# Pool arithmetic moved onto tensor_tensor with constant tiles, and spare instructions placed after semaphore waits in the attention mask and the inner feed-forward loop

A Trainium2 kernel in raw Bass, reviewed for correctness before it was run.

## The reference

~~~python
import numpy as np
import jax
import jax.numpy as jnp
def _softmax(x, axis=-1):
    return jax.nn.softmax(x, axis=axis)
def _gelu(x):
    return jax.nn.gelu(x, approximate=True)
def _silu(x):
    return jax.nn.silu(x)
def _sigmoid(x):
    return jax.nn.sigmoid(x)
def _layernorm(x, axis=-1, eps=1e-05):
    m = jnp.mean(x, axis=axis, keepdims=True)
    v = jnp.var(x, axis=axis, keepdims=True)
    return (x - m) / jnp.sqrt(v + eps)
def _scatter_add(tgt, idx, src, axis=0):
    return tgt.at[idx].add(src)
def _segment_sum(src, seg, n):
    return jax.ops.segment_sum(src, seg, n)
kernel_name = 'mk_macaron_d1_jaxref_r8_70bdfe'
def setup_inputs(seed: int=0):
    np.random.seed(seed)
    _w = jnp.asarray
    def _L0_attn_setup():
        import jax, jax.numpy as jnp
        import numpy as np
        import math
        D_MODEL = 128
        N_HEADS = 16
        D_K = D_MODEL // N_HEADS
        D_FF = 512
        ROPE_THETA = 10000.0
        EPS = 1e-05
        def _rms_norm(x, w):
            rms = jnp.sqrt(EPS + jnp.mean(x * x, axis=-1, keepdims=True))
            return x / rms * w
        def _rope_tables(seq_len):
            pos = jnp.arange(seq_len, dtype=jnp.float32)
            k = jnp.arange(D_K) // 2
            angles = pos[:, None] / jnp.power(ROPE_THETA, 2.0 * k.astype(jnp.float32) / D_K)
            cos = jnp.cos(angles)
            sin = jnp.sin(angles)
            idx = jnp.arange(D_K)
            even = idx % 2 == 0
            sin = sin * jnp.where(even, -1.0, 1.0)
            pair_swaps = idx + jnp.where(even, 1, -1)
            return (cos, sin, pair_swaps)
        def _apply_rope(t, cos, sin, pair_swaps):
            return t * cos + t[..., pair_swaps] * sin
        key = jax.random.key(seed)
        ks = jax.random.split(key, 10)
        B, S = (4, 256)
        s = 0.02
        return {'x': jax.random.normal(ks[0], (B, S, D_MODEL), dtype=jnp.float32), 'wq': jax.random.normal(ks[1], (D_MODEL, D_MODEL), dtype=jnp.float32) * s, 'wk': jax.random.normal(ks[2], (D_MODEL, D_MODEL), dtype=jnp.float32) * s, 'wv': jax.random.normal(ks[3], (D_MODEL, D_MODEL), dtype=jnp.float32) * s, 'wo': jax.random.normal(ks[4], (D_MODEL, D_MODEL), dtype=jnp.float32) * s, 'norm1_w': jnp.ones((D_MODEL,), dtype=jnp.float32), 'norm2_w': jnp.ones((D_MODEL,), dtype=jnp.float32), 'w1': jax.random.normal(ks[5], (D_FF, D_MODEL), dtype=jnp.float32) * s, 'w2': jax.random.normal(ks[6], (D_MODEL, D_FF), dtype=jnp.float32) * s, 'w3': jax.random.normal(ks[7], (D_FF, D_MODEL), dtype=jnp.float32) * s}
    _L0_attn_in = _L0_attn_setup()
    def _L0_ffn_setup():
        import jax, jax.numpy as jnp
        import numpy as np
        D_IN, D_HID = (128, 512)
        def _ternary(key, shape):
            return jax.random.randint(key, shape, -1, 2).astype(jnp.float32)
        def _tlin(x, w, s):
            return jnp.einsum('bsi,oi->bso', x, w) * s
        key = jax.random.key(seed)
        ks = jax.random.split(key, 12)
        inv = lambda fan: 1.0 / np.sqrt(fan).astype(np.float32)
        return {'x': jax.random.normal(ks[0], (4, 256, D_IN), dtype=jnp.float32), 'w1_w': _ternary(ks[1], (D_HID, D_IN)), 'w1_s': jax.random.uniform(ks[2], (D_HID,), dtype=jnp.float32) * inv(D_IN), 'w2_w': _ternary(ks[3], (D_HID, D_IN)), 'w2_s': jax.random.uniform(ks[4], (D_HID,), dtype=jnp.float32) * inv(D_IN), 'h1_w': _ternary(ks[5], (D_HID, D_HID)), 'h1_s': jax.random.uniform(ks[6], (D_HID,), dtype=jnp.float32) * inv(D_HID), 'h2_w': _ternary(ks[7], (D_HID, D_HID)), 'h2_s': jax.random.uniform(ks[8], (D_HID,), dtype=jnp.float32) * inv(D_HID), 'w3_w': _ternary(ks[9], (D_IN, D_HID)), 'w3_s': jax.random.uniform(ks[10], (D_IN,), dtype=jnp.float32) * inv(D_HID)}
    _L0_ffn_in = _L0_ffn_setup()
    _d = {'L0_attn_x': _L0_attn_in['x'], 'L0_attn_wq': _L0_attn_in['wq'], 'L0_attn_wk': _L0_attn_in['wk'], 'L0_attn_wv': _L0_attn_in['wv'], 'L0_attn_wo': _L0_attn_in['wo'], 'L0_attn_norm1_w': _L0_attn_in['norm1_w'], 'L0_attn_norm2_w': _L0_attn_in['norm2_w'], 'L0_attn_w1': _L0_attn_in['w1'], 'L0_attn_w2': _L0_attn_in['w2'], 'L0_attn_w3': _L0_attn_in['w3'], 'L0_ffn_w1_w': _L0_ffn_in['w1_w'], 'L0_ffn_w1_s': _L0_ffn_in['w1_s'], 'L0_ffn_w2_w': _L0_ffn_in['w2_w'], 'L0_ffn_w2_s': _L0_ffn_in['w2_s'], 'L0_ffn_h1_w': _L0_ffn_in['h1_w'], 'L0_ffn_h1_s': _L0_ffn_in['h1_s'], 'L0_ffn_h2_w': _L0_ffn_in['h2_w'], 'L0_ffn_h2_s': _L0_ffn_in['h2_s'], 'L0_ffn_w3_w': _L0_ffn_in['w3_w'], 'L0_ffn_w3_s': _L0_ffn_in['w3_s']}
    _x0 = _d['L0_attn_x']
    _d['L0_attn_x'] = jax.random.normal(jax.random.fold_in(jax.random.key(seed), 1), (8, 512, 128), dtype=_x0.dtype)
    del _x0
    return _d
def reference(L0_attn_x, L0_attn_wq, L0_attn_wk, L0_attn_wv, L0_attn_wo, L0_attn_norm1_w, L0_attn_norm2_w, L0_attn_w1, L0_attn_w2, L0_attn_w3, L0_ffn_w1_w, L0_ffn_w1_s, L0_ffn_w2_w, L0_ffn_w2_s, L0_ffn_h1_w, L0_ffn_h1_s, L0_ffn_h2_w, L0_ffn_h2_s, L0_ffn_w3_w, L0_ffn_w3_s):
    def _L0_attn_ref(x, wq, wk, wv, wo, norm1_w, norm2_w, w1, w2, w3):
        import jax, jax.numpy as jnp
        import numpy as np
        import math
        D_MODEL = 128
        N_HEADS = 16
        D_K = D_MODEL // N_HEADS
        D_FF = 512
        ROPE_THETA = 10000.0
        EPS = 1e-05
        def _rms_norm(x, w):
            rms = jnp.sqrt(EPS + jnp.mean(x * x, axis=-1, keepdims=True))
            return x / rms * w
        def _rope_tables(seq_len):
            pos = jnp.arange(seq_len, dtype=jnp.float32)
            k = jnp.arange(D_K) // 2
            angles = pos[:, None] / jnp.power(ROPE_THETA, 2.0 * k.astype(jnp.float32) / D_K)
            cos = jnp.cos(angles)
            sin = jnp.sin(angles)
            idx = jnp.arange(D_K)
            even = idx % 2 == 0
            sin = sin * jnp.where(even, -1.0, 1.0)
            pair_swaps = idx + jnp.where(even, 1, -1)
            return (cos, sin, pair_swaps)
        def _apply_rope(t, cos, sin, pair_swaps):
            return t * cos + t[..., pair_swaps] * sin
        B, S, _ = x.shape
        h = _rms_norm(x, norm1_w)
        q = h @ wq.T
        k = h @ wk.T
        v = h @ wv.T
        def split_heads(t):
            return t.reshape(B, S, N_HEADS, D_K).transpose(0, 2, 1, 3)
        q, k, v = (split_heads(q), split_heads(k), split_heads(v))
        cos, sin, pair_swaps = _rope_tables(S)
        q = _apply_rope(q, cos, sin, pair_swaps)
        k = _apply_rope(k, cos, sin, pair_swaps)
        scores = jnp.einsum('bhqd,bhkd->bhqk', q, k) / math.sqrt(D_K)
        causal = jnp.tril(jnp.ones((S, S), dtype=bool))
        scores = jnp.where(causal, scores, -jnp.inf)
        probs = jax.nn.softmax(scores, axis=-1)
        ctx = jnp.einsum('bhqk,bhkd->bhqd', probs, v)
        ctx = ctx.transpose(0, 2, 1, 3).reshape(B, S, D_MODEL)
        attn_out = ctx @ wo.T
        y = x + attn_out
        h2 = _rms_norm(y, norm2_w)
        p1 = h2 @ w1.T
        p1 = p1 * jax.nn.sigmoid(p1)
        ff = p1 * (h2 @ w3.T) @ w2.T
        return y + ff
    def _L0_ffn_ref(x, w1_w, w1_s, w2_w, w2_s, h1_w, h1_s, h2_w, h2_s, w3_w, w3_s):
        import jax, jax.numpy as jnp
        import numpy as np
        D_IN, D_HID = (128, 512)
        def _ternary(key, shape):
            return jax.random.randint(key, shape, -1, 2).astype(jnp.float32)
        def _tlin(x, w, s):
            return jnp.einsum('bsi,oi->bso', x, w) * s
        h = jax.nn.silu(_tlin(x, w1_w, w1_s)) * _tlin(x, w2_w, w2_s)
        h = jax.nn.gelu(_tlin(h, h1_w, h1_s), approximate=False)
        h = jax.nn.gelu(_tlin(h, h2_w, h2_s), approximate=False)
        return _tlin(h, w3_w, w3_s)
    x = L0_attn_x
    x = x + 0.5 * _L0_ffn_ref(_layernorm(x, axis=-1), L0_ffn_w1_w, L0_ffn_w1_s, L0_ffn_w2_w, L0_ffn_w2_s, L0_ffn_h1_w, L0_ffn_h1_s, L0_ffn_h2_w, L0_ffn_h2_s, L0_ffn_w3_w, L0_ffn_w3_s)
    x = x + _L0_attn_ref(_layernorm(x, axis=-1), L0_attn_wq, L0_attn_wk, L0_attn_wv, L0_attn_wo, L0_attn_norm1_w, L0_attn_norm2_w, L0_attn_w1, L0_attn_w2, L0_attn_w3)
    x = x + 0.5 * _L0_ffn_ref(_layernorm(x, axis=-1), L0_ffn_w1_w, L0_ffn_w1_s, L0_ffn_w2_w, L0_ffn_w2_s, L0_ffn_h1_w, L0_ffn_h1_s, L0_ffn_h2_w, L0_ffn_h2_s, L0_ffn_w3_w, L0_ffn_w3_s)
    return x
_drawn_inputs = setup_inputs
def setup_inputs(seed=0):
    import zlib
    import numpy as np
    out = dict(_drawn_inputs(seed))
    spreads = {'L0_attn_norm1_w': (1.0, 0.2), 'L0_attn_norm2_w': (1.0, 0.2)}
    factors = {}
    for name, (base, spread) in spreads.items():
        noise = np.random.default_rng([zlib.crc32(name.encode()), seed]).standard_normal(out[name].shape)
        drawn = base * np.exp(spread * noise) if base else spread * noise
        out[name] = jnp.asarray(drawn.astype(out[name].dtype))
    for name, factor in factors.items():
        out[name] = (out[name] * factor).astype(out[name].dtype)
    return out
~~~

## The kernel before

This version passed the check below.

Parts that the change does not touch are left out, as marked.

~~~python
from contextlib import ExitStack
import concourse.bass as bass
from concourse import mybir
F32 = mybir.dt.float32
F32R = mybir.dt.float32r
BF16 = mybir.dt.bfloat16
I32 = mybir.dt.int32
ALU = mybir.AluOpType
ACT = mybir.ActivationFunctionType
AX_X = mybir.AxisListType.X
P = 128
B, S, D = 8, 512, 128
NT = S // P
HID = 512
KC = HID // P
NH, DK = 16, 8
HG = 4
NG = NH // HG
EPS = 1e-5
SCALE = DK ** -0.5
MASKED = -1e30
HI, LO = 0, 1
EXACT_W = [(HI, HI), (HI, LO)]
ALL4 = [(HI, HI), (LO, HI), (LO, LO), (HI, LO)]
SPLIT3 = [(HI, HI), (LO, HI), (HI, LO)]
NE = 96
NPART = 3
M_ROW = NPART * NPART * DK
class BankPlan:
# ... lines 30 to 36 left out
    def filled(self, it, name):
        return it * self.n + (self.index[name] + 1)
    def read(self, it, name):
        i = self.index[name]
        who = self.uses[i][1]
        return it * self.per[who] + (self.per[who] + sum(r == who for _, r in self.uses[:i + 1]))
    def last_user(self, it, name):
        i = self.index[name] % len(self.banks)
        before = [k for k in range(self.index[name]) if k % len(self.banks) == i]
        if before:
            k = before[-1]
            return self.uses[k][1], self.read(it, self.uses[k][0])
        k = [k for k in range(self.n) if k % len(self.banks) == i][-1]
        who = self.uses[k][1]
# ... lines 51 to 61 left out
def inner_ffn_uses():
# ... lines 63 to 66 left out
    uses += [(("iy", j), "act") for j in range(2)]
    uses += [(("iyT", j), "dve") for j in range(2)]
    return uses
def product(pe, out, weights, data, chunks, parts):
# ... lines 71 to 74 left out
class Ffn:
    NSLOT = 4
    def __init__(self, nc, sb, sem, psum, constants, weights, plan, inner):
# ... lines 78 to 85 left out
        self.stats = sb("stats", [P, 2, NT, 6], F32)
        self.mv = sb("mv", [P, 2, NT, 2], F32)
        self.var = sb("var", [P, 2, NT], F32)
        self.rstd = sb("rstd", [P, 2, NT], F32)
        self.spare = sb("spare", [P, 4], F32)
        self.filled = sem("banks_filled")
        self.act_read, self.dve_read = sem("act_read"), sem("dve_read")
        self.hi_ready, self.lo_ready = sem("hi_ready"), sem("lo_ready")
        self.xn_ready, self.xT_hi = sem("xn_ready"), sem("xT_hi")
# ... lines 95 to 99 left out
    def read_sem(self, who):
        return self.act_read if who == "act" else self.dve_read
    def slot(self, layer, j, c):
        base = {"ia": 0, "a": self.first, "h1": self.first + 2 * KC, "h2": self.first + 4 * KC}[layer]
        return base + KC * j + c
    def bank(self, name):
        return self.psum[:, self.plan.bank(name), :]
    def norm_count(self, it, which, j):
        return (it * self.norms + which) * 2 + (j + 1)
    def pool_rstd(self, pool, it, which, j, mean_square):
        n = self.norm_count(it, which, j)
        pool.wait_ge(self.moments, n)
        steps = (n - 1) * 3
        if mean_square:
            self.nc.gpsimd.tensor_tensor(self.rstd[:, j], self.mv[:, j, :, 0], self.mv[:, j, :, 0],
                                         ALU.mult).then_inc(self.pool_step, 1)
            pool.wait_ge(self.pool_step, steps + 1)
            self.nc.gpsimd.tensor_tensor(self.var[:, j], self.mv[:, j, :, 1], self.rstd[:, j],
                                         ALU.add).then_inc(self.pool_step, 1)
            pool.wait_ge(self.pool_step, steps + 2)
            self.nc.gpsimd.tensor_scalar(self.var[:, j], self.var[:, j], EPS, None,
                                         ALU.add).then_inc(self.pool_step, 1)
        else:
            self.nc.gpsimd.tensor_scalar(self.var[:, j], self.mv[:, j, :, 1], EPS, None,
                                         ALU.add).then_inc(self.pool_step, 3)
        pool.wait_ge(self.pool_step, steps + 3)
        self.nc.gpsimd.tensor_tensor(self.rstd[:, j], self.var[:, j], self.w.minus_half[:, 0:NT],
                                     ALU.pow).then_inc(self.rstd_ready, 1)
    def dve_moments(self, dve, j, src):
        for i in range(NT):
            last = self.nc.vector.bn_stats(self.stats[:, j, i], src[:, i, :])
        last.then_inc(self.stats_ready, 1)
    def dve_aggregate(self, dve, j):
        for i in range(NT):
            last = self.nc.vector.bn_aggr(self.mv[:, j, i], self.stats[:, j, i])
        last.then_inc(self.moments, 1)
    def dve_normalise(self, dve, it, which, j, src, subtract_mean):
        n = self.norm_count(it, which, j)
        dve.wait_ge(self.rstd_ready, n)
        for i in range(NT):
            if subtract_mean:
                last = self.nc.vector.tensor_scalar(self.xn[:, j, i], src[:, i, :], self.mv[:, j, i, 0:1],
                                                    self.rstd[:, j, i:i + 1], ALU.subtract, ALU.mult)
            else:
# ... lines 144 to 146 left out
    def dve_split_xT(self, dve, it, which, j, name, weight):
# ... lines 148 to 150 left out
        if weight is None:
            self.nc.vector.tensor_copy(self.xT[:, j, HI], bank).then_inc(self.xT_hi, 1)
            dve.wait_ge(self.xT_hi, n)
            self.nc.vector.tensor_tensor(self.xT[:, j, LO], bank, self.xT[:, j, HI].bitcast(F32),
                                         ALU.subtract).then_inc(self.dve_read, 1)
        else:
            self.nc.vector.tensor_scalar(self.xT[:, j, HI], bank, weight, None,
                                         ALU.mult).then_inc(self.xT_hi, 1)
            dve.wait_ge(self.xT_hi, n)
            self.nc.vector.scalar_tensor_tensor(self.xT[:, j, LO], bank, weight, self.xT[:, j, HI].bitcast(F32),
                                                ALU.mult, ALU.subtract).then_inc(self.dve_read, 1)
    def pe_bank(self, pe, it, name):
        who, value = self.plan.last_user(it, name)
# ... lines 164 to 171 left out
    def pe_first(self, pe, it, j, tname, aname, uname, wa, wu, parts):
        pe.wait_ge(self.dve_read, self.plan.read(it, (tname, j)))
        for c in range(KC):
            for name, w in ((aname, wa), (uname, wu)):
# ... lines 176 to 197 left out
    def pe_transpose_out(self, pe, it, j, name, yname):
        bank = self.pe_bank(pe, it, (name, j))
        pe.wait_ge(self.act_read, self.plan.read(it, (yname, j)))
        for i in range(NT):
            last = pe.transpose(bank[:, i * P:(i + 1) * P], self.yT[:, j, i * P:(i + 1) * P], self.w.ident[:, :])
# ... lines 203 to 205 left out
    def act_first(self, act, it, j, aname, scale, dst):
        for c in range(KC + 1):
# ... lines 208 to 214 left out
            if c > 0:
                idx = self.slot(aname, j, c - 1)
                uname = "iu" if aname == "ia" else "u"
                act.wait_ge(self.dve_read, self.plan.read(it, (uname, j, c - 1)))
                act.activation(self.H[:, j, dst, c - 1, HI], self.hf[:, idx % self.NSLOT],
                               ACT.Copy).then_inc(self.hi_ready, 1)
# ... lines 221 to 233 left out
    def dve_first(self, dve, it, j, aname, uname, scale, dst):
        for c in range(KC + 1):
            if c < KC:
                idx = self.slot(aname, j, c)
                if idx >= self.NSLOT:
                    dve.wait_ge(self.lo_ready, it * self.per + idx - self.NSLOT + 1)
                dve.wait_ge(self.act_read, self.plan.read(it, (aname, j, c)))
                dve.wait_ge(self.filled, self.plan.filled(it, (uname, j, c)))
                slot = idx % self.NSLOT
                s = 1.0 if scale is None else scale[:, c:c + 1]
                self.nc.vector.scalar_tensor_tensor(self.hf[:, slot], self.bank((uname, j, c)), s, self.g[:, slot],
                                                    ALU.mult, ALU.mult).then_inc(self.dve_read, 1)
            if c > 0:
                idx = self.slot(aname, j, c - 1)
# ... lines 248 to 251 left out
    def dve_hidden(self, dve, it, j, layer, dst):
        for c in range(KC):
            idx = self.slot(layer, j, c)
            dve.wait_ge(self.act_read, self.plan.read(it, (layer, j, c)))
            self.nc.vector.tensor_tensor(self.H[:, j, dst, c, LO], self.g[:, idx % self.NSLOT],
                                         self.H[:, j, dst, c, HI].bitcast(F32),
                                         ALU.subtract).then_inc(self.lo_ready, 1)
    def dve_add(self, dve, it, j, name, x):
        dve.wait_ge(self.filled, self.plan.filled(it, (name, j)))
        self.nc.vector.tensor_tensor(x, x, self.bank((name, j)), ALU.add).then_inc(self.dve_read, 1)
    def pe_outer(self, pe, it, parts):
        w, which = self.fw, self.norms - 1
# ... lines 264 to 299 left out
RING = [4, 5, 6]
CTX_BANK = 7
UNITS = 5
NV = 16
EXT_DMAS = 2 * NPART * NPART + 1
class AttentionBuffers:
    def __init__(self, sb):
        self.wa = sb("wa", [P, 2, 4 * D], F32R)
        self.Y = sb("Y", [P, 2, NT, D], F32)
        self.hn = sb("hn", [P, NT, D], F32)
        self.hT = sb("hT", [P, 2, S], F32R)
        self.stats = sb("stats", [P, NT, 6], F32)
        self.mv = sb("mv", [P, NT, 2], F32)
        self.small = sb("small", [P, 4, NT], F32)
        self.rstd = sb("rstd", [P, NT], F32)
        self.both = sb("both", [P, NT], F32)
        self.cos_part = sb("cos_part", [P, 2, 2 * D], F32)
        self.sin_part = sb("sin_part", [P, 2, 2 * D], F32)
        self.qk = sb("qk", [P, NT, 2, DK, NH], F32)
        self.part = sb("part", [P, 2, NPART, S], BF16)
        self.rest = sb("rest", [P, 2, S], F32)
        self.ext = [[sb(f"{n}_ext{p}", [NE, NH, S], BF16) for n in ("q", "k")] for p in range(2)]
        self.V = [sb(f"V{p}", [P, NT, NH, NV], F32) for p in range(2)]
        self.neg_max = sb("neg_max", [P, 2, NT, HG], F32)
        self.neg_max2 = sb("neg_max2", [P, NT, 2, HG], BF16)
        self.max_rows = sb("max_rows", [2 * HG, S], BF16)
        self.PT = sb("PT", [P, 2, UNITS, 2 * S], F32)
        self.ctxs = sb("ctxs", [P, 2, S], F32)
        self.recip = sb("recip", [P, 2, NT, HG], F32)
        self.ctxn = sb("ctxn", [P, NT, NH, DK], F32)
        self.cT = sb("cT", [P, 2, S], F32R)
        self.aT = sb("aT", [P, S], F32)
        self.ident16 = sb("ident16", [P, P], BF16)
        self.mask16 = sb("mask16", [P, P], BF16)
        self.fill16 = sb("fill16", [P, 2, P], BF16)
        self.tab = sb("tab", [P, 2, NT, DK], F32)
class Attention:
    def __init__(self, nc, bufs, psum, w, x, y2, plan, sem, shared, first):
        self.nc, self.t, self.psum, self.w, self.x, self.y2, self.plan = nc, bufs, psum, w, x, y2, plan
        self.first = first
        self.ext_loaded, self.m_loaded = shared
        self.s_filled = sem("filled")
        self.s_act_read = sem("act_read")
        self.s_dve_read = sem("dve_read")
        self.s_stats_ready = sem("stats_ready")
        self.s_moments = sem("moments")
        self.s_pool_step = sem("pool_step")
        self.s_factors = sem("factors")
        self.s_hn_ready = sem("hn_ready")
        self.s_hT_hi = sem("hT_hi")
        self.s_rope_step = sem("rope_step")
        self.s_qk_hi = sem("qk_hi")
        self.s_parts_ready = sem("parts_ready")
        self.s_max_hi = sem("max_hi")
        self.s_max_ready = sem("max_ready")
# ... lines 355 to 365 left out
        who, value = self.plan.last_user(b, name)
        pe.wait_ge(self.s_act_read if who == "act" else self.s_dve_read, value)
        return self.bank(name)
    def dve_moments(self, dve, b, s):
        for i in range(NT):
            last = self.nc.vector.bn_stats(self.t.stats[:, i], self.x[:, s, i, :])
        last.then_inc(self.s_stats_ready, 1)
    def dve_aggregate(self, dve, b):
        for i in range(NT):
            last = self.nc.vector.bn_aggr(self.t.mv[:, i], self.t.stats[:, i])
        last.then_inc(self.s_moments, 1)
    def pool_factors(self, pool, b):
        t, g, n = self.t, self.nc.gpsimd, 6
        pool.wait_ge(self.s_moments, b + 1)
        var = t.mv[:, :, 1]
        g.tensor_scalar(t.small[:, 0], var, EPS, None, ALU.add).then_inc(self.s_pool_step, 1)
        pool.wait_ge(self.s_pool_step, b * n + 1)
        g.tensor_tensor(t.rstd[:, :], t.small[:, 0], self.w.minus_half[:, :], ALU.pow).then_inc(self.s_pool_step, 1)
        pool.wait_ge(self.s_pool_step, b * n + 2)
        g.tensor_tensor(t.small[:, 1], var, t.rstd[:, :], ALU.mult).then_inc(self.s_pool_step, 1)
        pool.wait_ge(self.s_pool_step, b * n + 3)
        g.tensor_tensor(t.small[:, 2], t.small[:, 1], t.rstd[:, :], ALU.mult).then_inc(self.s_pool_step, 1)
        pool.wait_ge(self.s_pool_step, b * n + 4)
        g.tensor_scalar(t.small[:, 1], t.small[:, 2], EPS, None, ALU.add).then_inc(self.s_pool_step, 1)
        pool.wait_ge(self.s_pool_step, b * n + 5)
        g.tensor_tensor(t.small[:, 3], t.small[:, 1], self.w.minus_half[:, :], ALU.pow).then_inc(self.s_pool_step, 1)
        pool.wait_ge(self.s_pool_step, b * n + 6)
        g.tensor_tensor(t.both[:, :], t.small[:, 3], t.rstd[:, :], ALU.mult).then_inc(self.s_factors, 1)
    def dve_normalise(self, dve, b, s, par):
        t = self.t
        dve.wait_ge(self.s_factors, b + 1)
        for i in range(NT):
            last = self.nc.vector.tensor_scalar(t.hn[:, i], self.x[:, s, i, :], t.mv[:, i, 0:1], t.both[:, i:i + 1],
                                                ALU.subtract, ALU.mult)
        last.then_inc(self.s_hn_ready, 1)
        for i in range(NT):
            self.nc.vector.tensor_scalar(t.Y[:, par, i], self.x[:, s, i, :], t.mv[:, i, 0:1], t.rstd[:, i:i + 1],
                                         ALU.subtract, ALU.mult)
    def pe_hT(self, pe, b):
# ... lines 405 to 416 left out
    def pe_qkv(self, pe, b):
        t = self.t
        pe.wait_ge(self.s_dve_read, self.plan.read(b, ("hT",)))
        for i in range(NT):
            bank = self.pe_bank(pe, b, ("qkv", i))
# ... lines 422 to 425 left out
    def dve_rope(self, dve, b, par):
        t, v = self.t, self.nc.vector
        for i in range(NT):
# ... lines 429 to 431 left out
            if i >= 2:
                dve.wait_ge(self.s_dve_read, self.plan.read(b, ("qkv", i - 2)))
            cos = t.tab[:, 0, i:i + 1, :].to_broadcast([P, 2 * NH, DK])
            v.tensor_tensor(t.cos_part[:, slot].rearrange("p (n d) -> p n d", d=DK), qk, cos, ALU.mult)
            sin = t.tab[:, 1, i:i + 1, :].to_broadcast([P, 2 * NH, DK]).rearrange("p n (d e) -> p n d e", e=2)
            swapped = t.sin_part[:, slot].rearrange("p (n d e) -> p n d e", d=DK // 2, e=2)
            v.tensor_tensor(swapped[:, :, :, ::-1],
# ... lines 439 to 441 left out
            v.tensor_tensor(t.qk[:, i].rearrange("p q d h -> p q h d"),
                            t.cos_part[:, slot].rearrange("p (q h d) -> p q h d", q=2, d=DK),
                            t.sin_part[:, slot].rearrange("p (q h d) -> p q h d", q=2, d=DK), ALU.add)
            v.tensor_copy(t.V[par][:, i, :, 0:DK],
                          bank[:, 2 * D:3 * D].rearrange("p (h d) -> p h d", d=DK)).then_inc(self.s_dve_read, 1)
    def pe_qkT(self, pe, b):
        for n in range(2):
            bank = self.pe_bank(pe, b, ("qkT", n))
            pe.wait_ge(self.s_dve_read, self.plan.read(b, ("qkv", NT - 1)))
            for i in range(NT):
                last = pe.transpose(bank[:, i * P:(i + 1) * P],
                                    self.t.qk[:, i, n].rearrange("p d h -> p (d h)"), self.w.ident[:, :])
            last.then_inc(self.s_filled, 1)
    def act_qkT(self, act, b, loads_before):
        for n in range(2):
            act.wait_ge(self.s_filled, self.plan.filled(b, ("qkT", n)))
            if loads_before is not None:
                act.wait_ge(self.ext_loaded, loads_before)
            act.activation(self.t.part[:, n, 0], self.bank(("qkT", n)), ACT.Copy).then_inc(self.s_qk_hi, 1)
    def dve_rest(self, dve, b):
        for n in range(2):
            dve.wait_ge(self.s_qk_hi, b * 2 + (n + 1))
            self.nc.vector.tensor_tensor(self.t.rest[:, n], self.bank(("qkT", n)), self.t.part[:, n, 0],
                                         ALU.subtract).then_inc(self.s_dve_read, 1)
    def pool_parts(self, pool, b):
        t, g = self.t, self.nc.gpsimd
        for n in range(2):
            pool.wait_ge(self.s_dve_read, self.plan.read(b, ("qkT", n)))
            g.tensor_copy(t.part[:, n, 1], t.rest[:, n]).then_inc(self.s_parts_ready, 1)
            pool.wait_ge(self.s_parts_ready, b * 4 + (2 * n + 1))
            g.tensor_tensor(t.part[:, n, 2], t.rest[:, n], t.part[:, n, 1],
                            ALU.subtract).then_inc(self.s_parts_ready, 1)
    def sp_ext(self, sp, b, par):
        t = self.t
        for n in range(2):
            sp.wait_ge(self.s_parts_ready, b * 4 + (2 * n + 2))
            for a in range(NPART):
                for c in range(NPART):
                    row = DK * (NPART * a + c)
                    part = t.part[:, n, c if n == 0 else a, :]
                    sp.dma_start(t.ext[par][n][row:row + DK, :, :], part).then_inc(self.ext_loaded, 16)
            if n == 0:
                sp.dma_start(t.ext[par][0][M_ROW:M_ROW + 2, :, :], t.fill16[:, 0, :]).then_inc(self.ext_loaded, 16)
    def pe_max(self, pe, b, g, par, loads):
# ... lines 486 to 507 left out
    def dve_max_parts(self, dve, b, g, slot):
        t, v = self.t, self.nc.vector
        n = b * NG + slot
        dve.wait_ge(self.s_dve_read, self.plan.read(b, ("max", g, max_units(g)[-1])))
        v.tensor_copy(t.neg_max2[:, :, 0], t.neg_max[:, g % 2]).then_inc(self.s_max_hi, 1)
        dve.wait_ge(self.s_max_hi, n + 1)
# ... lines 514 to 528 left out
    def sp_max(self, sp, b, g, par):
        sp.wait_ge(self.s_act_read, self.plan.read(b, ("mT", g)))
        for n in range(2):
            sp.dma_start(self.t.ext[par][0][M_ROW + n:M_ROW + n + 1, HG * g:HG * (g + 1), :],
# ... lines 533 to 546 left out
                last = pe.matmul(both[:, col:col + width], k_ext[:, HG * g + h, j * P:(j + 1) * P],
                                 q_ext[:, HG * g + h, j * P:S], start=True, stop=True)
            last.then_inc(self.s_scores, 1)
    def act_exp(self, act, b, g):
        t = self.t
        for u in range(UNITS):
            n = UNITS * g + u
            if u == 0:
                act.wait_ge(self.s_ctx, b * NG + (g + 3))
            act.wait_ge(self.s_scores, b * (NG * UNITS) + (n + 1))
            act.activation(t.PT[:, g % 2, u], self.psum[:, 2 * (n % 2):2 * (n % 2) + 2, :].rearrange("p n s -> p (n s)"),
                           ACT.Exp, scale=SCALE).then_inc(self.s_exps, 1)
    def pool_mask(self, pool, b, g):
        t = self.t
        pool.wait_ge(self.s_exps, b * (NG * UNITS) + (UNITS * (g + 1) + 2))
        heads = t.PT[:, g % 2, 0:HG, :]
        views = [heads[:, :, 0:P], heads[:, :, S:S + P], heads[:, :, S + 3 * P:],
                 t.PT[:, g % 2, HG, :].rearrange("p (h q) -> p h q", h=HG)[:, :, 0:P]]
        for v in views:
            self.nc.gpsimd.affine_select(out=v, in_=v, compare_op=ALU.is_ge, fill=0.0, base=0,
                                         pattern=[[0, HG], [1, P]], channel_multiplier=-1).then_inc(self.s_masks, 1)
    def pe_context(self, pe, b, g, par):
        t = self.t
        pe.wait_ge(self.s_masks, b * (NG * 4) + 4 * (g + 1))
        pe.wait_ge(self.s_ctx_read, b * NG + (g + 1))
        for j in range(NT):
            for h in range(HG):
                unit, col = {0: (h, 0), 1: (h, S), 3: (h, S + 3 * P), 2: (HG, h * 2 * P)}[j]
                last = pe.matmul(self.psum[32 * h:32 * h + NV, CTX_BANK, j * P:S], t.V[par][:, j, HG * g + h, :],
                                 t.PT[:, g % 2, unit, col:col + S - j * P], start=(j == 0), stop=(j == NT - 1))
        last.then_inc(self.s_ctx, 1)
# ... lines 578 to 586 left out
    def dve_ctxT(self, dve, b, g):
# ... lines 588 to 592 left out
        v.tensor_tensor(t.ctxn[:, :, HG * g:HG * (g + 1), :], ctx[:, :, :, 0:DK],
                        t.recip[:, g % 2].unsqueeze(3).to_broadcast([P, NT, HG, DK]),
                        ALU.mult).then_inc(self.s_dve_read, 1)
    def pe_cT(self, pe, b):
        bank = self.pe_bank(pe, b, ("cT",))
        pe.wait_ge(self.s_dve_read, self.plan.read(b, ("ctxT", NG - 1)))
        for i in range(NT):
            last = pe.transpose(bank[:, i * P:(i + 1) * P], self.t.ctxn[:, i].rearrange("p h d -> p (h d)"),
# ... lines 601 to 609 left out
    def pe_wo(self, pe, b):
        t = self.t
        bank = self.pe_bank(pe, b, ("wo",))
        pe.wait_ge(self.s_dve_read, self.plan.read(b, ("cT",)))
        product(pe, bank, lambda k, p: t.wa[:, p, 3 * D:4 * D], lambda k, p: t.cT[:, p], 1,
                SPLIT3).then_inc(self.s_filled, 1)
# ... lines 616 to 618 left out
    def pe_attn(self, pe, b):
        bank = self.pe_bank(pe, b, ("attn",))
        pe.wait_ge(self.s_act_read, self.plan.read(b, ("wo",)))
        for i in range(NT):
            last = pe.transpose(bank[:, i * P:(i + 1) * P], self.t.aT[:, i * P:(i + 1) * P], self.w.ident[:, :])
        last.then_inc(self.s_filled, 1)
    def dve_attn(self, dve, b, s, par):
        dve.wait_ge(self.s_filled, self.plan.filled(b, ("attn",)))
        y2, xs = (v[:, s].rearrange("p i d -> p (i d)") for v in (self.y2, self.x))
        self.nc.vector.tensor_tensor(y2, self.t.Y[:, par].rearrange("p i d -> p (i d)"), self.bank(("attn",)),
                                     ALU.add).then_inc(self.s_dve_read, 1)
        dve.wait_ge(self.s_dve_read, self.plan.read(b, ("attn",)))
        self.nc.vector.tensor_tensor(xs, xs, y2, ALU.add).then_inc(self.s_x_done, 1)
class FfnWeights:
    def __init__(self, nc, sb, sem, drams):
# ... lines 634 to 661 left out
                                         ALU.subtract).then_inc(self.lo_done, 1)
def bass_macaron(nc, x_in, ffn_w12, ffn_h, ffn_w3, ffn_scales, ffn_s3, attn_qkvo, attn_w13, attn_w2,
                 attn_norms, tables, out):
    half = B // 2
    with ExitStack() as ctx:
        def sem(name):
            return ctx.enter_context(nc.semaphore(name))
        def keep(name, shape, dt):
            return ctx.enter_context(nc.sbuf_tensor(name, shape, dt))
        class Constants:
            scale = keep("scale", [P, 4, KC], F32)
            half_s3 = keep("half_s3", [P, 1], F32)
            norms = keep("norms", [P, 2], F32)
            ident = keep("ident", [P, P], F32)
            minus_half = keep("minus_half", [P, NT], F32)
        w = Constants()
        ones = keep("ones", [P, 1], F32)
        lo_sums = keep("lo_sums", [P, 8], F32)
        flag = keep("flag", [1, 1], I32)
        x = keep("x", [P, B, NT, D], F32)
        y2 = keep("y2", [P, B, NT, D], F32)
        psum = ctx.enter_context(nc.psum_tensor("psum", [P, 8, S], F32))
        drams = (ffn_w12, ffn_h, ffn_w3)
        with ExitStack() as scope:
            def sb(name, shape, dt):
                return scope.enter_context(nc.sbuf_tensor("b1_" + name, shape, dt))
            def sem1(name):
                return sem("b1_" + name)
            plan = BankPlan(ffn_uses(), list(range(8)))
            fw = FfnWeights(nc, sb, sem1, drams)
            f = Ffn(nc, sb, sem1, psum, w, fw, plan, inner=False)
# ... lines 693 to 698 left out
            with nc.Block() as block:
                @block.sync
                def _(sp):
# ... lines 702 to 708 left out
                    sp.dma_start(x[:, 2:B], x_view(2, B)).then_inc(x_loaded[1], 16)
                @block.gpsimd
                def _(pool):
                    pool.wait_ge(const_set, 1)
# ... lines 713 to 716 left out
                def _(act):
                    act.sem_inc(f.act_read, plan.per["act"])
                    fw.act_hi(act, pieces)
                    act.wait_ge(const_set, 1)
                    for n, (_, raw, split) in enumerate(fw.pieces):
                        act.wait_ge(fw.lo_done, n + 1)
                        act.activation(raw, split[:, LO].bitcast(F32), ACT.Abs,
                                       accum_out=lo_sums[:, n:n + 1]).then_inc(w_sum, 1)
                    act.wait_ge(const_set, 2)
                    with act.Fori(0, half) as it:
                        f.act_outer(act, it)
                @block.vector
                def _(dve):
                    dve.sem_inc(f.dve_read, plan.per["dve"])
                    nc.vector.memset(w.minus_half[:, :], -0.5)
                    nc.vector.memset(lo_sums[:, :], 0.0)
                    nc.vector.memset(ones[:, :], 1.0).then_inc(const_set, 1)
                    dve.wait_ge(x_loaded[0], 16)
                    for j in range(2):
                        f.dve_moments(dve, j, x[:, j])
                    for j in range(2):
                        dve.wait_ge(f.stats_ready, j + 1)
                        f.dve_aggregate(dve, j)
                    fw.dve_lo(dve, pieces)
                    for j in range(2):
                        f.dve_normalise(dve, 0, 0, j, x[:, j], True)
                    dve.wait_ge(const_loaded, 64)
                    nc.vector.tensor_scalar(w.half_s3[:, :], w.half_s3[:, :], 0.5, None,
                                            ALU.mult).then_inc(const_set, 1)
                    dve.wait_ge(w_sum, len(pieces))
                    nc.vector.tensor_reduce(lo_sums[:, 7:8], lo_sums[:, 0:5], AX_X,
                                            ALU.add).then_inc(sums_added, 1)
                    dve.wait_ge(flag_sum, 1)
                    nc.vector.tensor_scalar(flag[:, :], psum[0:1, 0, 0:1], 0.0, None,
# ... lines 751 to 792 left out
        with ExitStack() as scope:
            def sb(name, shape, dt):
                return scope.enter_context(nc.sbuf_tensor("b2_" + name, shape, dt))
            bufs = AttentionBuffers(sb)
            raw = sb("raw", [P, 4 * D], F32)
            raw_mask = sb("raw_mask", [P, P], F32)
            shared = sem("ext_loaded"), sem("m_loaded")
            loads = EXT_DMAS * 16
            def attention(prefix, uses, first):
                return Attention(nc, bufs, psum, w, x, y2, BankPlan(uses, RING),
                                 lambda n: sem(prefix + n), shared, first)
            a = attention("b2a_", prologue_uses(), 0)
# ... lines 805 to 807 left out
            with nc.Block() as block:
                @block.sync
                def _(sp):
                    sp.dma_start(raw[:, :], attn_qkvo).then_inc(wa_loaded, 16)
                    sp.dma_start(raw_mask[:, :], tables[:, P:2 * P]).then_inc(tab_loaded, 16)
                    sp.dma_start(bufs.tab[:, :, :, :].rearrange("p n i d -> p (n i d)"),
                                 tables[:, 2 * P:]).then_inc(tab_loaded, 16)
                    sp.wait_ge(set16, 2)
                    for par in range(2):
                        sp.dma_start(bufs.ext[par][1][M_ROW:M_ROW + 2, :, :],
                                     bufs.fill16[:, 1, :]).then_inc(ones_loaded, 16)
                    a.sp_ext(sp, 0, 0)
                    a.sp_max(sp, 0, 0, 0)
                    sp.wait_ge(shared[1], 32)
                @block.gpsimd
                def _(pool):
                    a.pool_factors(pool, 0)
                    a.pool_parts(pool, 0)
                @block.scalar
                def _(act):
                    act.sem_inc(a.s_act_read, a.plan.per["act"])
                    act.wait_ge(wa_loaded, 16)
                    act.activation(bufs.wa[:, HI], raw[:, :], ACT.Copy).then_inc(wa_hi, 1)
                    a.act_qkT(act, 0, None)
                    a.act_mT(act, 0, 0, None)
                @block.vector
                def _(dve):
                    v = nc.vector
                    dve.sem_inc(a.s_dve_read, a.plan.per["dve"])
                    a.dve_moments(dve, 0, 0)
                    dve.wait_ge(a.s_stats_ready, 1)
                    a.dve_aggregate(dve, 0)
                    v.memset(bufs.fill16[:, 0, :], 0.0)
                    v.memset(bufs.fill16[:, 1, :], 1.0)
                    for par in range(2):
                        for n in range(2):
                            v.memset(bufs.ext[par][n][64:NE, :, :], 0.0)
                        v.memset(bufs.V[par][:, :, :, :], 0.0)
                    v.memset(psum[:, CTX_BANK, :], 0.0)
                    v.tensor_copy(bufs.ident16[:, :], w.ident[:, :]).then_inc(set16, 1)
                    dve.wait_ge(set16, 1)
                    for par in range(2):
                        last = v.memset(bufs.V[par][:, :, :, DK:DK + 1], 1.0)
                    last.then_inc(set16, 1)
                    a.dve_normalise(dve, 0, 0, 0)
                    dve.wait_ge(wa_hi, 1)
                    v.tensor_tensor(bufs.wa[:, LO], raw[:, :], bufs.wa[:, HI].bitcast(F32),
                                    ALU.subtract).then_inc(wa_lo, 1)
                    dve.wait_ge(tab_loaded, 32)
                    v.tensor_copy(bufs.mask16[:, :], raw_mask[:, :]).then_inc(set16, 1)
                    a.dve_hT(dve, 0)
                    dve.wait_ge(set16, 3)
# ... lines 860 to 1004 left out
        with ExitStack() as scope:
            def sb(name, shape, dt):
                return scope.enter_context(nc.sbuf_tensor("b3_" + name, shape, dt))
# ... lines 1008 to 1020 left out
            with nc.Block() as block:
                @block.sync
                def _(sp):
# ... lines 1024 to 1028 left out
                    with sp.Fori(0, half) as it:
                        sp.wait_ge(f.dve_read, plan.read(it, ("yT", 1)))
                        sp.dma_start(out_pairs[it], x_pairs[:, it]).then_inc(stored, 16)
                    sp.wait_ge(stored, 16 * half)
                @block.gpsimd
                def _(pool):
                    with pool.Fori(0, half) as it:
# ... lines 1036 to 1053 left out
                def _(dve):
                    dve.sem_inc(f.dve_read, plan.per["dve"])
                    def split_weights():
                        for n in range(3):
# ... lines 1058 to 1062 left out
                    with dve.Fori(0, half) as it:
                        for j in range(2):
                            f.dve_moments(dve, j, y2[:, it * 2 + j])
                        for j in range(2):
                            dve.wait_ge(f.stats_ready, f.norm_count(it, 0, j))
                            nc.vector.memset(f.spare[:, j:j + 1], 0.0)
                            f.dve_aggregate(dve, j)
                        for j in range(2):
                            f.dve_normalise(dve, it, 0, j, y2[:, it * 2 + j], False)
                        for j in range(2):
                            f.dve_split_xT(dve, it, 0, j, "iT", w.norms[:, 1:2])
                        for j in range(2):
                            f.dve_first(dve, it, j, "ia", "iu", None, 0)
                        for j in range(2):
                            f.dve_add(dve, it, j, "iyT", x[:, it * 2 + j].rearrange("p i d -> p (i d)"))
                        for j in range(2):
                            dve.wait_ge(f.dve_read, plan.read(it, ("iyT", j)))
                            f.dve_moments(dve, j, x[:, it * 2 + j])
                        for j in range(2):
                            dve.wait_ge(f.stats_ready, f.norm_count(it, 1, j))
                            nc.vector.memset(f.spare[:, 2 + j:3 + j], 0.0)
                            f.dve_aggregate(dve, j)
                        for j in range(2):
                            f.dve_normalise(dve, it, 1, j, x[:, it * 2 + j], True)
                        for j in range(2):
                            f.dve_split_xT(dve, it, 1, j, "xT", None)
                        for j in range(2):
                            f.dve_first(dve, it, j, "a", "u", w.scale[:, 1], 0)
                        for layer, dst in (("h1", 1), ("h2", 0)):
                            for j in range(2):
                                f.dve_hidden(dve, it, j, layer, dst)
                        for j in range(2):
                            f.dve_add(dve, it, j, "yT", x[:, it * 2 + j].rearrange("p i d -> p (i d)"))
                @block.tensor
                def _(pe):
                    def loop(parts):
                        with pe.Fori(0, half) as it:
# ... lines 1100 to 1105 left out
                            for j in range(2):
                                f.pe_transpose_out(pe, it, j, "iyT", "iy")
                            f.pe_outer(pe, it, parts)
                    pe.wait_ge(i_lo, 3)
# ... lines 1110 to 1115 left out
def kernel(**inputs):
# ... lines 1117 to 1144 left out
    for name, v in arrays.items():
        v = np.ascontiguousarray(v)
        fed[f"in_{name}"] = v
        args.append(nc.dram_tensor(f"in_{name}", v.shape, mybir.dt.from_np(v.dtype), kind="ExternalInput").ap())
    out = nc.dram_tensor("out_x", (B, S, D), F32, kind="ExternalOutput").ap()
# ... lines 1150 to 1153 left out
~~~

## The change

The change makes the Pool engine's small arithmetic use `tensor_tensor` only. Epsilon comes from a new constant tile `w.eps`, and the bf16 cast in `pool_parts` becomes an add of a broadcast zero tile. In `pool_mask`, and before the second moments of the last block, a tiny spare instruction now follows the semaphore wait, so that `affine_select` and `bn_stats` are not the first instruction after it. The two per-half waits before those moments become one wait for the later half, and the results should be unchanged.

~~~diff
--- before.py
+++ after.py
@@ -116,12 +116,12 @@
             pool.wait_ge(self.pool_step, steps + 1)
             self.nc.gpsimd.tensor_tensor(self.var[:, j], self.mv[:, j, :, 1], self.rstd[:, j],
                                          ALU.add).then_inc(self.pool_step, 1)
             pool.wait_ge(self.pool_step, steps + 2)
-            self.nc.gpsimd.tensor_scalar(self.var[:, j], self.var[:, j], EPS, None,
+            self.nc.gpsimd.tensor_tensor(self.var[:, j], self.var[:, j], self.w.eps[:, :],
                                          ALU.add).then_inc(self.pool_step, 1)
         else:
-            self.nc.gpsimd.tensor_scalar(self.var[:, j], self.mv[:, j, :, 1], EPS, None,
+            self.nc.gpsimd.tensor_tensor(self.var[:, j], self.mv[:, j, :, 1], self.w.eps[:, :],
                                          ALU.add).then_inc(self.pool_step, 3)
         pool.wait_ge(self.pool_step, steps + 3)
         self.nc.gpsimd.tensor_tensor(self.rstd[:, j], self.var[:, j], self.w.minus_half[:, 0:NT],
                                      ALU.pow).then_inc(self.rstd_ready, 1)
@@ -319,8 +319,10 @@
         self.part = sb("part", [P, 2, NPART, S], BF16)
         self.rest = sb("rest", [P, 2, S], F32)
         self.ext = [[sb(f"{n}_ext{p}", [NE, NH, S], BF16) for n in ("q", "k")] for p in range(2)]
         self.V = [sb(f"V{p}", [P, NT, NH, NV], F32) for p in range(2)]
+        self.zero = sb("zero", [P, 1], F32)
+        self.spare = sb("spare", [P, 1], F32)
         self.neg_max = sb("neg_max", [P, 2, NT, HG], F32)
         self.neg_max2 = sb("neg_max2", [P, NT, 2, HG], BF16)
         self.max_rows = sb("max_rows", [2 * HG, S], BF16)
         self.PT = sb("PT", [P, 2, UNITS, 2 * S], F32)
@@ -377,17 +379,17 @@
     def pool_factors(self, pool, b):
         t, g, n = self.t, self.nc.gpsimd, 6
         pool.wait_ge(self.s_moments, b + 1)
         var = t.mv[:, :, 1]
-        g.tensor_scalar(t.small[:, 0], var, EPS, None, ALU.add).then_inc(self.s_pool_step, 1)
+        g.tensor_tensor(t.small[:, 0], var, self.w.eps[:, :], ALU.add).then_inc(self.s_pool_step, 1)
         pool.wait_ge(self.s_pool_step, b * n + 1)
         g.tensor_tensor(t.rstd[:, :], t.small[:, 0], self.w.minus_half[:, :], ALU.pow).then_inc(self.s_pool_step, 1)
         pool.wait_ge(self.s_pool_step, b * n + 2)
         g.tensor_tensor(t.small[:, 1], var, t.rstd[:, :], ALU.mult).then_inc(self.s_pool_step, 1)
         pool.wait_ge(self.s_pool_step, b * n + 3)
         g.tensor_tensor(t.small[:, 2], t.small[:, 1], t.rstd[:, :], ALU.mult).then_inc(self.s_pool_step, 1)
         pool.wait_ge(self.s_pool_step, b * n + 4)
-        g.tensor_scalar(t.small[:, 1], t.small[:, 2], EPS, None, ALU.add).then_inc(self.s_pool_step, 1)
+        g.tensor_tensor(t.small[:, 1], t.small[:, 2], self.w.eps[:, :], ALU.add).then_inc(self.s_pool_step, 1)
         pool.wait_ge(self.s_pool_step, b * n + 5)
         g.tensor_tensor(t.small[:, 3], t.small[:, 1], self.w.minus_half[:, :], ALU.pow).then_inc(self.s_pool_step, 1)
         pool.wait_ge(self.s_pool_step, b * n + 6)
         g.tensor_tensor(t.both[:, :], t.small[:, 3], t.rstd[:, :], ALU.mult).then_inc(self.s_factors, 1)
@@ -466,9 +468,10 @@
     def pool_parts(self, pool, b):
         t, g = self.t, self.nc.gpsimd
         for n in range(2):
             pool.wait_ge(self.s_dve_read, self.plan.read(b, ("qkT", n)))
-            g.tensor_copy(t.part[:, n, 1], t.rest[:, n]).then_inc(self.s_parts_ready, 1)
+            g.tensor_tensor(t.part[:, n, 1], t.rest[:, n], t.zero[:, :].to_broadcast([P, S]),
+                            ALU.add).then_inc(self.s_parts_ready, 1)
             pool.wait_ge(self.s_parts_ready, b * 4 + (2 * n + 1))
             g.tensor_tensor(t.part[:, n, 2], t.rest[:, n], t.part[:, n, 1],
                             ALU.subtract).then_inc(self.s_parts_ready, 1)
     def sp_ext(self, sp, b, par):
@@ -558,8 +561,9 @@
                            ACT.Exp, scale=SCALE).then_inc(self.s_exps, 1)
     def pool_mask(self, pool, b, g):
         t = self.t
         pool.wait_ge(self.s_exps, b * (NG * UNITS) + (UNITS * (g + 1) + 2))
+        self.nc.gpsimd.tensor_tensor(t.spare[:, :], t.zero[:, :], t.zero[:, :], ALU.add)
         heads = t.PT[:, g % 2, 0:HG, :]
         views = [heads[:, :, 0:P], heads[:, :, S:S + P], heads[:, :, S + 3 * P:],
                  t.PT[:, g % 2, HG, :].rearrange("p (h q) -> p h q", h=HG)[:, :, 0:P]]
         for v in views:
@@ -673,8 +677,9 @@
             half_s3 = keep("half_s3", [P, 1], F32)
             norms = keep("norms", [P, 2], F32)
             ident = keep("ident", [P, P], F32)
             minus_half = keep("minus_half", [P, NT], F32)
+            eps = keep("eps", [P, NT], F32)
         w = Constants()
         ones = keep("ones", [P, 1], F32)
         lo_sums = keep("lo_sums", [P, 8], F32)
         flag = keep("flag", [1, 1], I32)
@@ -728,8 +733,9 @@
                 @block.vector
                 def _(dve):
                     dve.sem_inc(f.dve_read, plan.per["dve"])
                     nc.vector.memset(w.minus_half[:, :], -0.5)
+                    nc.vector.memset(w.eps[:, :], EPS)
                     nc.vector.memset(lo_sums[:, :], 0.0)
                     nc.vector.memset(ones[:, :], 1.0).then_inc(const_set, 1)
                     dve.wait_ge(x_loaded[0], 16)
                     for j in range(2):
@@ -836,8 +842,9 @@
                     dve.sem_inc(a.s_dve_read, a.plan.per["dve"])
                     a.dve_moments(dve, 0, 0)
                     dve.wait_ge(a.s_stats_ready, 1)
                     a.dve_aggregate(dve, 0)
+                    v.memset(bufs.zero[:, :], 0.0)
                     v.memset(bufs.fill16[:, 0, :], 0.0)
                     v.memset(bufs.fill16[:, 1, :], 1.0)
                     for par in range(2):
                         for n in range(2):
@@ -1074,10 +1081,11 @@
                         for j in range(2):
                             f.dve_first(dve, it, j, "ia", "iu", None, 0)
                         for j in range(2):
                             f.dve_add(dve, it, j, "iyT", x[:, it * 2 + j].rearrange("p i d -> p (i d)"))
-                        for j in range(2):
-                            dve.wait_ge(f.dve_read, plan.read(it, ("iyT", j)))
+                        dve.wait_ge(f.dve_read, plan.read(it, ("iyT", 1)))
+                        nc.vector.memset(f.spare[:, 0:1], 0.0)
+                        for j in range(2):
                             f.dve_moments(dve, j, x[:, it * 2 + j])
                         for j in range(2):
                             dve.wait_ge(f.stats_ready, f.norm_count(it, 1, j))
                             nc.vector.memset(f.spare[:, 2 + j:3 + j], 0.0)
~~~

## The check

The check is the build for the chip, then a run in the instruction-level simulator with its race detector on. The run must end, and the outputs must be finite and agree with the reference within bounds. The ways it can end:

A. it passes
B. a data race: two accesses to the same memory (SBUF, PSUM or DRAM) that nothing orders, a PSUM bank conflict among them
C. a semaphore race: a wait that different increments can meet, or an increment or clear that is not ordered with a wait and can change what the wait sees
D. deadlock or hang: instructions wait on each other for ever, whether the build finds the cycle, the simulator stops, or the run times out
E. NaN or inf turns up in an output or on the way
F. wrong values: finite, but they differ from the reference by more than the check allows
G. a read of memory that was never written or still holds another tile's data, or an access out of bounds
H. the build refuses the kernel: no space, an operand or instruction that the hardware rules do not allow, or a check of the builder such as low-precision accumulation
I. the chip stops the program with an error

## The review, before the run

**`w.eps`.** It is written once by the Vector engine, between `minus_half` and `nc.vector.memset(ones[:, :], 1.0).then_inc(const_set, 1)`. Pool starts with `pool.wait_ge(const_set, 1)`, the order that already protects `minus_half`. The tile is [P, 4], as are `self.var[:, j]`, `self.mv[:, j, :, 1]`, `t.small[:, 0]` and `var`. Safe.

**Step counts.** In `pool_rstd` the increments are still 1+1+1 on the mean-square path and 3 on the other. `pool_factors` keeps five increments of `s_pool_step` below its last wait, plus the sixth from the `pow` into `small[:, 3]`. No wait value moved. In-place `var + eps` is elementwise over identical patterns. Safe.

**`t.zero`.** The Vector engine writes it in the prologue, after `dve_aggregate`. Pool first reads it in `pool_parts`, behind `pool.wait_ge(self.s_dve_read, self.plan.read(b, ("qkT", n)))`. The initial `sem_inc` supplies only `per["dve"]`. The wait asks for more, and only later Vector instructions supply that, so the memset is complete. The next block reads `zero` with no writer left, and the buffers object is shared. It is never read unwritten.

**The cast.** `rest + 0.0` rounded to bf16 equals the old copy except for the sign of a zero. The output dtype matches the bf16 subtract that follows. `to_broadcast([P, S])` from [P, 1] is a zero-step read like the ones on `t.tab` and `t.recip`.

**Inner loop of the last block.** Both `dve_add` calls already precede the waits. `("iyT", 1)` follows `("iyT", 0)` in the uses list, and only the Vector engine raises `dve_read` after its initial increment. One wait on index 1 therefore covers both halves. It creates no new cycle, because the second `dve_add` was already issued before the first moments.

**Column 0 of `f.spare`.** It is now written twice per trip. Between the writes, `dve_aggregate` raises `moments`, Pool answers with `rstd_ready`, and `dve_normalise` waits on it. The next trip's write comes after further waits of the same kind. Ordered.

**Space.** The visible attention buffers take about 165 KB per partition. `x`, `y2` and the constants add about 33.5 KB. The total is near 199 KB, and the Trainium skill's SBUF page gives about 208 KiB usable. The additions are 24 bytes before padding.

**Least trusted place.** `tensor_tensor(t.spare[:, :], t.zero[:, :], t.zero[:, :], ALU.add)` in `pool_mask` has no increment and always writes the same [P, 1] tile. Nobody reads it, so only write-after-write matters.

Mask g waits for `UNITS * (g + 1) + 2` in `s_exps`, meaning all exponentials of group g. `act_exp` waits for `s_ctx` at `b * NG + (g + 3)`. If that semaphore starts at NG, this means context g-2 is finished, which fits the two-deep `PT`. The chain mask, `s_masks`, `pe_context`, `s_ctx`, exp, `s_exps`, mask thus orders g-2 before g. It orders g-1 before g only if PE runs context g-1 before the last scores of g, and that loop is not shown.

Otherwise only Pool's program order separates the two writes, as far as `pool_mask` itself shows. Each core writes the same partitions of the same bytes, and four `affine_select` instructions lie between. A detector that demands a semaphore for same-engine overwrites would report a race here.

The existing code leans towards caution. It waits on `set16` between two overlapping `V` memsets, and `f.spare` uses four columns. Several other same-engine waits, such as `lo_ready` in `dve_first`, look redundant, so these waits do not prove that such a rule exists. In-order writes from one engine with no reader cannot give a wrong value.

**Semaphores.** The mask still raises `s_masks` four times per group. No wait lost its producer.

**Chances:** A 0.52, B 0.37, C 0.02, D 0.02, E 0.01, F 0.02, G 0.01, H 0.03, I 0.00.

Forecast: A

## The result

The version failed with a data race.

~~~text
RaceCondition: Single-core race (core 0)
WRITE(b2_spare) without proper synchronization with prior op WRITE(b2_spare) which is Pool instruction #53, but this WRITE is only synchronized with Pool instructions through #52.
Prior Instruction I-2287 :  PL TensorTensor wait:S[b2b_exps]>=R[Pool_tmp_2284] out=[dt.float32@b2_spare_set:[[1, 128], [1, 1]]] in=[dt.float32@b2_zero_set:[[1, 128], [1, 1]], dt.float32@b2_zero_set:[[1, 128], [1, 1]]] op=AluOpType.add 
Current Instruction I-2295 :  PL TensorTensor wait:S[b2b_exps]>=R[Pool_tmp_2292] out=[dt.float32@b2_spare_set:[[1, 128], [1, 1]]] in=[dt.float32@b2_zero_set:[[1, 128], [1, 1]], dt.float32@b2_zero_set:[[1, 128], [1, 1]]] op=AluOpType.add 
~~~

## The repair

A later version passed the same check. Against the failing version:

~~~diff
--- before.py
+++ after.py
@@ -556,28 +556,30 @@
             n = UNITS * g + u
             if u == 0:
                 act.wait_ge(self.s_ctx, b * NG + (g + 3))
             act.wait_ge(self.s_scores, b * (NG * UNITS) + (n + 1))
             act.activation(t.PT[:, g % 2, u], self.psum[:, 2 * (n % 2):2 * (n % 2) + 2, :].rearrange("p n s -> p (n s)"),
                            ACT.Exp, scale=SCALE).then_inc(self.s_exps, 1)
     def pool_mask(self, pool, b, g):
         t = self.t
         pool.wait_ge(self.s_exps, b * (NG * UNITS) + (UNITS * (g + 1) + 2))
-        self.nc.gpsimd.tensor_tensor(t.spare[:, :], t.zero[:, :], t.zero[:, :], ALU.add)
+        pool.wait_ge(self.s_masks, b * (NG * 5) + 5 * g)
+        self.nc.gpsimd.tensor_tensor(t.spare[:, :], t.zero[:, :], t.zero[:, :],
+                                     ALU.add).then_inc(self.s_masks, 1)
         heads = t.PT[:, g % 2, 0:HG, :]
         views = [heads[:, :, 0:P], heads[:, :, S:S + P], heads[:, :, S + 3 * P:],
                  t.PT[:, g % 2, HG, :].rearrange("p (h q) -> p h q", h=HG)[:, :, 0:P]]
         for v in views:
             self.nc.gpsimd.affine_select(out=v, in_=v, compare_op=ALU.is_ge, fill=0.0, base=0,
                                          pattern=[[0, HG], [1, P]], channel_multiplier=-1).then_inc(self.s_masks, 1)
     def pe_context(self, pe, b, g, par):
         t = self.t
-        pe.wait_ge(self.s_masks, b * (NG * 4) + 4 * (g + 1))
+        pe.wait_ge(self.s_masks, b * (NG * 5) + 5 * (g + 1))
         pe.wait_ge(self.s_ctx_read, b * NG + (g + 1))
         for j in range(NT):
             for h in range(HG):
                 unit, col = {0: (h, 0), 1: (h, S), 3: (h, S + 3 * P), 2: (HG, h * 2 * P)}[j]
                 last = pe.matmul(self.psum[32 * h:32 * h + NV, CTX_BANK, j * P:S], t.V[par][:, j, HG * g + h, :],
                                  t.PT[:, g % 2, unit, col:col + S - j * P], start=(j == 0), stop=(j == NT - 1))
         last.then_inc(self.s_ctx, 1)
     def act_context(self, act, b, g):
         act.wait_ge(self.s_ctx, b * NG + (g + 5))
~~~

## Which parts matter

Each of these was run through the same check:

- only the part of the repair at lines 565 to 565 (from `self.nc.gpsimd.tensor_tensor(t.spare[:, :], t.zero[:, :], t.zero[:, :]`) of the failing version: failed with a data race ("RaceCondition: Single-core race (core 0) / READ(b2_PT) without proper synchronization with prior op WRITE(b2_PT) which is Pool instruction #48, but this READ is only synchronized with Pool instructions through #47. / Prior Instruction I-2264 :  PL TensorScalarAffineSelect out=[dt.float32@b2_PT_set+4096:[[10240, 128], [256, 4], [1, 128]]] in=[R[Pool_zero], dt.float32@b2_PT_set+4096:[[10240, 128], [256, 4], [1, 128]]] base=0 pattern=[[0, 4], [1, 128]] channel_multiplier=-1 compare_op=AluOpType.is_ge fill_value=nan  update:S[b2b_masks]++1")
- only the part of the repair at lines 574 to 574 (from `pe.wait_ge(self.s_masks, b * (NG * 4) + 4 * (g + 1))`) of the failing version: deadlocked ("DeadlockException: Deadlock detected! / simulate(): machine quiescent with 9 timeline(s) still parked — deadlock: /   core 0 I-2135: parked on SemWait { wait: SyncWait { sync_type: semaphore, id: 157, ant_name: Some("b2b_act_read"), wait_mode: sem_ge_reg, wait_value: None, wait_reg: Some("SP_tmp_2132") }, receive_overhead_ns: 0 }")

## Why

The fault is one line in `pool_mask`: `self.nc.gpsimd.tensor_tensor(t.spare[:, :], t.zero[:, :], t.zero[:, :], ALU.add)`. It writes the same [P, 1] tile in every group and carries no `then_inc`. For the pair that the run reports, no wait in front of the second write covers the first.

The message names two Pool writes of `b2_spare`, I-2287 and I-2295. Their waits use `Pool_tmp_2284` and `Pool_tmp_2292`. Between I-2287 and the second call's first number lie 2288 to 2291, as many as the four `affine_select` instructions. The two writes therefore belong to adjacent calls of `pool_mask`. Which `g` they are is not fixed by the text.

The only wait in a call is on `s_exps`, for the exponentials of group g. `act_exp` waits for `s_ctx` at `b * NG + (g + 3)`. `act_context`, visible in the repair, waits at `b * NG + (g + 5)` for its group, so the semaphore starts at NG and `g + 3` means that context g-2 is finished. `pe_context` waits for `s_masks`, so the chain reaches back to mask g-2.

That depth suits `t.PT[:, g % 2]`, which has two halves. The spare tile has one copy and needs mask g-1. The message agrees: the prior write is Pool instruction #53 and synchronisation reaches only #52, the instruction just before it. Nothing of the preceding call is covered. The four selects between the writes do raise `s_masks`, but Pool does not wait on it.

The repair has two coupled parts. On Pool, `pool.wait_ge(self.s_masks, b * (NG * 5) + 5 * g)` and the new `.then_inc(self.s_masks, 1)` make the next spare write wait until all five instructions of every earlier group have completed. This really orders the writes; it does not hide them from the detector. On PE, the wait becomes `b * (NG * 5) + 5 * (g + 1)`, because each group now gives five increments.

The runs of parts show that neither half stands alone:

- With the Pool part only, PE waits for four of five increments. In the first group that means the spare and three selects. The fourth select writes `PT` at offset 4096, which is `HG * 2 * S`, the view of unit `HG`. The run reports exactly that: write #48, read synchronised through #47.
- With the PE part only, PE asks for five per group while Pool gives four. Pool's selects come before `pe_context` in the data flow, and over all groups their total stays short of what the last `pe_context` wants, so PE must park there at the latest. The quoted waiter is SP on `b2b_act_read`, one of nine parked timelines. Where the lock first closes depends on engine loops that are left out.

The `eps` tile, the zero tile, the cast in `pool_parts` and the inner loop of the last block have nothing to do with it. The repair leaves them alone and passes.

The evidence does not settle whether less would do. Keeping four increments and adding only a Pool wait for `s_masks` at `b * (NG * 4) + 4 * g` may also satisfy the detector, since its message counts "through" a Pool instruction and the selects follow the spare (not run). Two spare columns indexed by `g % 2` would match the depth of the chain (not run).

## On a chip

Harm to the results is unlikely: both instructions write the same zeros to the same partitions, and since `t.spare` is introduced by this change and used only in `pool_mask`, nothing reads it. The Trainium skill's GPSIMD page says that Pool program order does not synchronise the eight cores, but the stale case it describes needs a read of partitions that a different core wrote. This rests on the code and that page; no run on a chip is shown.

## The review in hindsight

The review named the right line, the missing increment and the two-deep chain, put B at 0.37, and still chose A.

The step that went wrong is "In-order writes from one engine with no reader cannot give a wrong value." That is true of the values, but the question was whether anything orders the two accesses. The review had already answered that, on a condition about PE that it could not check: "Otherwise only Pool's program order separates the two writes." It then leaned, without support, towards a detector that accepts program order on one engine.

It dismissed the evidence against this with "these waits do not prove that such a rule exists". The visible code pointed the other way. `pool_factors` puts a `pool.wait_ge(self.s_pool_step, ...)` between every two dependent Pool steps. The prologue puts `dve.wait_ge(set16, 1)` between two overlapping `V` memsets by the same engine, the same write-after-write shape. The earlier `f.spare` gave each of its writes in a trip its own column. Against that habit, a write to a single tile that the next call overwrites, with no visible wait sure to cover the earlier write, was the exception.

The order of scores and contexts on PE was in lines left out, so leaving that conditional was fair. The clearances of `eps`, `zero`, space and the single `iyT` wait are consistent with the repaired version passing with those lines unchanged.

## What to carry to other kernels

When a small scratch write is added to a loop with hand-made semaphores, ask which wait proves the previous write of that same tile complete. Program order on one engine did not satisfy the race detector here, even for constant data that nobody reads. A chain that protects a double-buffered tile may reach back only to the turn before last, as here, so check separately what covers a single-copy tile beside it. When an increment is added to a shared semaphore, change every waiter's count in the same edit: the halves of this repair gave another race and a deadlock when applied alone.
